# A change to a kernel

A Trainium2 kernel in raw Bass. Each change is traced through the code before it is run; then its result is given, and at the end why.

## The inputs

From the reference program:

~~~python
kernel_name = 'mk_cond_seq_d4_seqx_r8_7ae296'
~~~

The reference program's inputs, by name, type and shape:

~~~text
x: float32 [32, 128, 144]
cond_1152: float32 [32, 144]
L0_cond_g1: float32 [1]
L0_cond_g2: float32 [1]
L0_cond_qkv_w: float32 [432, 144]
L0_cond_qkv_b: float32 [432]
L0_cond_qg: float32 [1]
L0_cond_kg: float32 [1]
L0_cond_proj_w: float32 [144, 144]
L0_cond_proj_b: float32 [144]
L0_cond_fc1_w: float32 [576, 144]
L0_cond_fc1_b: float32 [576]
L0_cond_fc2_w: float32 [144, 576]
L0_cond_fc2_b: float32 [144]
L0_cond_ada_w: float32 [864, 144]
L0_cond_ada_b: float32 [864]
L1_cond_w_qkv: float32 [144, 432]
L1_cond_b_qkv: float32 [432]
L1_cond_w_proj: float32 [144, 144]
L1_cond_b_proj: float32 [144]
L1_cond_w_fc1: float32 [144, 576]
L1_cond_b_fc1: float32 [576]
L1_cond_w_fc2: float32 [576, 144]
L1_cond_b_fc2: float32 [144]
L1_cond_w_ada: float32 [144, 864]
L1_cond_b_ada: float32 [864]
L2_cond_qkv_w: float32 [144, 432]
L2_cond_qkv_b: float32 [432]
L2_cond_out_w: float32 [144, 144]
L2_cond_out_b: float32 [144]
L2_cond_w1: float32 [144, 576]
L2_cond_b1: float32 [576]
L2_cond_w2: float32 [576, 144]
L2_cond_b2: float32 [144]
L2_cond_ada_w: float32 [144, 864]
L2_cond_ada_b: float32 [864]
L3_cond_qkv_w: float32 [144, 432]
L3_cond_qkv_b: float32 [432]
L3_cond_proj_w: float32 [144, 144]
L3_cond_proj_b: float32 [144]
L3_cond_fc1_w: float32 [144, 576]
L3_cond_fc1_b: float32 [576]
L3_cond_fc2_w: float32 [576, 144]
L3_cond_fc2_b: float32 [144]
L3_cond_ada_w: float32 [144, 864]
L3_cond_ada_b: float32 [864]
~~~

## The kernel

This version passes the check below. Parts that the changes do not touch are left out, as marked.

~~~python
from contextlib import ExitStack
import concourse.bass as bass
from concourse import mybir
F32 = mybir.dt.float32
BF16 = mybir.dt.bfloat16
ALU = mybir.AluOpType
ACT = mybir.ActivationFunctionType
AX_X = mybir.AxisListType.X
LAYERS = 4
KINDS = "aaat"
SEQS, TOK, DIM = 32, 128, 144
HEADS = 16
# ... lines 13 to 18 left out
GB = 4
GT = GB * TOK
GROUPS = SEQS // GB
QKM = 96
QKT = 2 * DIM // QKM
FCT = 5
# ... lines 25 to 31 left out
CHUNKS = HEADS // CH
STEPS = GB * CHUNKS
AHEAD = 3 * CHUNKS
# ... lines 35 to 53 stand in the diff
    flips = ["T1_0", "T1_1"] if nxt else []
    qk = ["QK0", "QK1", "QK2"] if nxt == "a" else []
    tok = ["Q0", "Q1", "Q2", "Q3"] if nxt == "t" else []
    vals = ["V0", "V1"] if nxt == "a" else []
    maxT = ["mT0", "mT1"] if nxt == "a" else []
    if this is None:
        return flips + qk + tok + vals + maxT
    if this == "a":
        start = ["mT2", "mT3"] + flips + qk[:1] + ["OD0"] + qk[1:] + ["OD1"]
# ... lines 63 to 69 stand in the diff
    bank = LIN_BANK[use]
    same = [name for name in order[:order.index(use)] if LIN_BANK[name] == bank]
    if same:
        return same[-1], 0
    if this is None:
        return None, 0
# ... lines 76 to 84 stand in the diff
    "t1_done": 2, "t2_done": 2,
    "h1_ready_act": 4, "h1_ready_dve": 4, "h2_ready_act": 4, "h2_ready_dve": 4,
    "qk_done": QKT, "qk_taken": QKT, "qk_high": QKT, "qk_mid": QKT, "qk_low": QKT,
    "v_done": 2, "v_ready": 2,
    "score_done": STEPS, "max_done": STEPS, "max_high": GB, "max_low": GB,
    "mT_done": GB, "mT_copied": GB,
    "st_done": STEPS, "exp_done": STEPS, "pv_done": STEPS,
    "o_copied": GB, "o_tok_done": GB, "o_recip": GB, "o_normed": GB, "o_flip_done": GB, "oT_ready": GB,
    "proj_done": 2, "proj_gated": 2, "x_attn": 2,
    "fc1_done": 2 * FCT, "gelu_ready": 2 * FCT, "fc2_done": 2, "mlp_gated": 2, "x_mlp": 2,
    "mods1": 2, "mods2": 2,
    "tok_done": GB, "tok_ready": GB, "tok_prod": GB, "tok_scores": GB, "tok_max": GB, "tok_less": GB,
# ... lines 97 to 99 left out
}
PER_GROUP_DMA = {"parts_stored": 3, "stack_loaded": 6, "m_loaded0": 2, "m_loaded1": 2, "m_loaded2": 2,
                 "m_loaded3": 2, "gates_loaded": 2,
# ... lines 103 to 108 stand in the diff
        self.seqs = range(h * n, (h + 1) * n)
        self.here = slice(h * n, (h + 1) * n)
        self.tokens = slice(h * n * TOK, (h + 1) * n * TOK)
# ... lines 112 to 117 left out
class Group:
    def __init__(self, base, reg=None):
        self.base, self.reg = base, reg
    def plus(self, n):
        return Group(self.base + n, self.reg)
    def times(self, n, more=0):
        whole = self.base * n + more
        return whole if self.reg is None else self.reg * n + whole
    @property
    def is_first(self):
        return self.reg is None and self.base == 0
    def in_layer(self, n):
        if self.reg is None:
            return (self.base % GROUPS) * n
        return self.reg * n + (self.base % GROUPS) * n
def blocks_kernel(nc, t, out):
    ctx = ExitStack()
    with ctx:
        def sb(name, shape, dt=F32):
            return ctx.enter_context(nc.sbuf_tensor(name, shape, dt))
# ... lines 138 to 140 left out
        w_h = [sb(f"w_h{l}", [128, W_COLS]) for l in range(LAYERS)]
        w_h_rem = [sb(f"w_h_rem{l}", [128, W_COLS], BF16) for l in range(LAYERS)]
        w_o = [sb(f"w_o{l}", [128, DIM]) for l in range(LAYERS)]
        w_o_rem = [sb(f"w_o_rem{l}", [REM + 1, DIM]) for l in range(LAYERS)]
        w_f2 = [sb(f"w_f2{l}", [128, FCT, DIM]) for l in range(LAYERS)]
        mod_main = sb("mod_main", [128, LAYERS, 4, SEQS])
        mod_rem = sb("mod_rem", [REM_ROWS, LAYERS, 4, SEQS])
# ... lines 148 to 159 left out
        hT = [sb(f"hT{i}", [128, GT]) for i in range(2)]
# ... lines 161 to 186 left out
        gelu = sb("gelu", [128, FCT, GT])
# ... lines 188 to 195 left out
        mod_last = norm2[0:REM, :].rearrange("p (l i b) -> p l i b", l=LAYERS, i=4)
# ... lines 197 to 204 left out
        tok_less = p_room[:, n0:2 * n0].rearrange("p (i n) -> p i n", i=2)
        tok_o = p_room[:, 2 * n0:2 * n0 + 4 * DIM].rearrange("p (i n) -> p i n", i=4)
# ... lines 207 to 212 stand in the diff
        c_exp_rem = sb("c_exp_rem", [REM, 2, SEQS])
        silu = sb("silu", [128, SEQS])
        silu_rem = sb("silu_rem", [REM + 1, SEQS])
        w_ada = [q_room[:, l * 6 * DIM:(l + 1) * 6 * DIM] for l in range(LAYERS)]
        flat = gelu[:, :, :].rearrange("p t n -> p (t n)")
        gate_rows = flat[0:SEQS, 0:LAYERS * 2 * DIM].rearrange("b (l n) -> b l n", l=LAYERS)
        w_ada_rem = [raw_room[0:REM + 1, l * 6 * DIM:(l + 1) * 6 * DIM] for l in range(LAYERS - 1)]
        w_ada_rem.append(flat[0:REM + 1, LAYERS * 2 * DIM:(LAYERS * 2 + 6) * DIM])
        w_stage = [k_room[:, l * W_COLS:(l + 1) * W_COLS] for l in range(LAYERS)]
# ... lines 222 to 233 left out
        gates_dram = nc.dram_tensor("gates_dram", [LAYERS, 2, SEQS, DIM], F32, kind="Internal").ap()
        mix_dram = nc.dram_tensor("mix_dram", [GB, HEADS, TOK, HD], F32, kind="Internal").ap()
        S = {name: ctx.enter_context(nc.semaphore(name)) for name in [*PER_GROUP, *PER_GROUP_DMA]}
        setup = {name: ctx.enter_context(nc.semaphore("set_" + name)) for name in (
            "x", "weights_first", "weights", "stage_clear", "staged", "split", "c", "ada0", "ada1", "ada2", "ada3", "gain", "const", "ones",
            "clear", "c_exp", "silu", "mods_done", "mods_kept", "gates_kept", "gates_stored", "picks", "carrier", "out")}
        block = ctx.enter_context(nc.Block())
        def need(eng, name, group, k, ago=0):
            unit = 1 if name in PER_GROUP else 16
            if name in TOKEN_ONLY:
                group = group.plus(-FIRST_TOKEN_GROUP)
            n = PER_GROUP[name] if name in PER_GROUP else PER_GROUP_DMA[name]
            value = group.times(unit * n, unit * (n * (1 - ago) + k + 1))
            if group.reg is None and value <= 0:
                return
            eng.wait_ge(S[name], value)
        def start_with(eng, names):
            for name in names:
                eng.sem_inc(S[name], PER_GROUP[name] if name in PER_GROUP else 16 * PER_GROUP_DMA[name])
        def layers(eng, body):
            for l in range(LAYERS):
# ... lines 255 to 260 stand in the diff
            return ("v_done", 1) if kinds[0] == "a" else ("tok_done", GB - 1)
        @block.sync
        def _(eng):
# ... lines 264 to 266 left out
            for l in range(LAYERS):
# ... lines 268 to 274 left out
            eng.wait_ge(setup["gates_kept"], LAYERS)
# ... lines 276 to 283 left out
            def load_stack(J):
                for i, (part, ready) in enumerate(((part_high, "qk_high"), (part_mid, "qk_mid"),
# ... lines 286 to 316 left out
            def load_max(J, b):
                need(eng, "mT_copied", J, b)
# ... lines 319 to 321 left out
            first = Group(0)
            load_gates(first, 0)
            load_stack(first)
            load_max(first, 0)
            load_max(first, 1)
            def body(G, l, nxt):
                if KINDS[l] == "a":
                    load_max(G, 2)
                    load_max(G, 3)
                else:
                    for b in range(GB):
                        mix(G, b)
                if nxt is not None and KINDS[nxt] == "a":
                    load_stack(G.plus(1))
                    load_max(G.plus(1), 0)
                    load_max(G.plus(1), 1)
                need(eng, "x_mlp", G, 1)
                eng.sem_inc(setup["carrier"], 1)
                if l == LAYERS - 1:
                    at = G.in_layer(GB)
                    eng.dma_start(out[bass.ds(at, GB)].rearrange("b t d -> t b d"), x[:, bass.ds(at, GB), :])\
                       .then_inc(setup["out"], 16)
                if nxt is not None:
                    load_gates(G.plus(1), nxt)
            layers(eng, body)
            eng.wait_ge(setup["out"], 16 * GROUPS)
        @block.gpsimd
        def _(eng):
# ... lines 350 to 374 left out
            def mods_of(J, l, i):
                need(eng, ("h1_ready_act", "h2_ready_act")[i], J, 3, ago=1)
                need(eng, ("h1_ready_dve", "h2_ready_dve")[i], J, 3, ago=1)
# ... lines 378 to 383 left out
            def rstd_of(J, i, h=0):
                piece = Piece(i, h)
                need(eng, ("n1_var", "n2_var")[i], J, piece.var + 2)
                need(eng, ("n1_ready", "n2_ready")[i], J, piece.normed, ago=1)
                eng.tensor_tensor(rstd[i][:, piece.here], var[i][:, piece.here], neg_half[:, piece.here], ALU.pow)\
                   .then_inc(S[("n1_rstd", "n2_rstd")[i]], 1)
# ... lines 390 to 407 left out
            eng.wait_ge(setup["mods_kept"], 2 * LAYERS + 1)
            eng.wait_ge(setup["const"], CONSTS)
# ... lines 410 to 424 stand in the diff
                mods_of(G, l, 1)
                if nxt and KINDS[nxt] == "a":
                    lows(G.plus(1))
                rstd_of(G, 1, 0)
# ... lines 429 to 438 stand in the diff
                eng.dma_start(x[:, h * n:(h + 1) * n, :], t["x"][h * n:(h + 1) * n].rearrange("b t d -> t b d"))\
                   .then_inc(setup["x"], 16)
            eng.dma_start(part_of[:, :], t["part_of"]).then_inc(setup["staged"], 16)
            eng.wait_ge(setup["stage_clear"], 1)
            for l in range(LAYERS):
# ... lines 444 to 449 left out
                eng.dma_start(w_h[l][:, :], t[f"h_w{l}"][0:128, :]).then_inc(done, 16)
# ... lines 451 to 456 left out
            eng.activation(c_exp[:, 0, :], cT[:, :], ACT.Exp, scale=-1.0).then_inc(setup["c_exp"], 1)
            eng.activation(c_exp_rem[:, 0, :], cT_rem[0:REM, :], ACT.Exp, scale=-1.0)\
               .then_inc(setup["c_exp"], 1)
            for l in range(LAYERS):
# ... lines 461 to 466 stand in the diff
                name, k = h_read_by(i, kinds)
                need(eng, name, J, k, ago=1)
                need(eng, ("h1_parts", "h2_parts")[i], J, (3, 7)[i], ago=1)
                bank = lin[LIN_BANK[("T1_0", "T2_0")[i]]]
                for b in range(2):
                    eng.activation(hT_last[i][:, b * TOK:(b + 1) * TOK], bank[0:REM_ROWS, b * 256 + TOK:(b + 1) * 256],
                                   ACT.Identity, bias=mods_rem[i][:, 0, b:b + 1],
                                   scale=mods_rem[i][:, 1, b:b + 1])\
                       .then_inc(S[("h1_ready_act", "h2_ready_act")[i]], 1)
                for b in range(2):
                    eng.activation(hT[i][:, b * TOK:(b + 1) * TOK], bank[:, b * 256:b * 256 + TOK], ACT.Identity,
                                   bias=mods[i][:, 0, b:b + 1], scale=mods[i][:, 1, b:b + 1])\
                       .then_inc(S[("h1_ready_act", "h2_ready_act")[i]], 1)
# ... lines 480 to 482 left out
            def head_norms(J):
# ... lines 484 to 486 left out
                eng.activation(norm_y[:, 0, :], norm_t[:, 0, :], ACT.Exp, scale=-0.5)\
                   .then_inc(S["norm_exp"], 1)
            def high(J, l, T):
# ... lines 490 to 497 left out
                eng.activation(part_high[:, T, :], src, ACT.Copy).then_inc(S["qk_high"], 1)
            def values(J, h):
# ... lines 500 to 503 left out
                eng.activation(v_aug[:, 2 * h:2 * h + 2, :, 0:HD],
                               bank[:, 0:2 * DIM].rearrange("p (b h d) -> p b h d", b=2, d=HD), ACT.Copy)\
                   .then_inc(S["v_ready"], 1)
            def copy_max(J, b):
                need(eng, "mT_done", J, b)
                need(eng, f"m_loaded{b}", J, 1, ago=1)
                eng.activation(max_T[:, b, :], lin_b[LIN_BANK[f"mT{b}"]][0:2 * HEADS, 0:TOK], ACT.Copy)\
                   .then_inc(S["mT_copied"], 1)
# ... lines 512 to 518 left out
            def copy_oT(G, b):
                need(eng, "o_flip_done", G, b)
                if b == 0:
                    need(eng, "proj_done", G, 1, ago=1)
                bank = lin[LIN_BANK[f"OD{b}"]]
                eng.activation(oT_rem[0:REM, b * TOK:(b + 1) * TOK], bank[0:REM, TOK:2 * TOK], ACT.Copy)
                eng.activation(oT[:, b * TOK:(b + 1) * TOK], bank[:, 0:TOK], ACT.Copy).then_inc(S["oT_ready"], 1)
            def token_qkv(J, b):
                need(eng, "tok_done", J, b)
                need(eng, "tok_weighted", J, b, ago=1)
                eng.activation(tok_qkv[:, b, :], lin[LIN_BANK[f"Q{b}"]][:, 0:3 * DIM], ACT.Copy)\
                   .then_inc(S["tok_ready"], 1)
            def token_exp(J, b):
                need(eng, "tok_less", J, b)
                eng.activation(tok_e[:, b % 2, :], tok_less[:, b % 2, :], ACT.Exp, scale=float(HD) ** -0.5)\
                   .then_inc(S["tok_exp"], 1)
            eng.wait_ge(setup["gates_stored"], 16)
            eng.wait_ge(setup["ones"], ONES)
            eng.wait_ge(setup["const"], CONSTS)
            first = Group(0)
            modulated(first, 0)
            for T in range(QKT):
                squares(first, T)
            head_norms(first)
            for T in range(QKT):
                high(first, 0, T)
            values(first, 0)
# ... lines 546 to 552 stand in the diff
                    if i >= PBUFS:
                        need(eng, "pv_done", G, i - PBUFS)
                    else:
                        need(eng, "pv_done", G, i - PBUFS + STEPS, ago=1)
                    eng.activation(probs[:, i % PBUFS, :], st_bank[i % 2][:, :], ACT.Exp, scale=float(HD) ** -0.5)\
                       .then_inc(S["exp_done"], 1)
                    if i == 5:
                        copy_max(G, 3)
                    if i == 7 and nxt is not None:
                        modulated(G.plus(1), 0, kinds)
                    if i in (9, 11, 13) and kinds[1] == "a":
                        if nxt == 0:
                            squares(G.plus(1), (i - 9) // 2)
                        else:
                            high(G.plus(1), nxt, (i - 9) // 2)
                    if i >= 6 and i % 4 == 2:
# ... lines 569 to 581 stand in the diff
                    copy_oT(G, 0)
                    copy_oT(G, 1)
                    if nxt is not None:
                        modulated(G.plus(1), 0, kinds)
# ... lines 586 to 593 stand in the diff
                        for T in range(QKT):
                            high(G.plus(1), 0, T)
                elif kinds[1] == "t":
                    for b in range(GB):
                        token_qkv(G.plus(1), b)
                for h in range(2):
                    half = slice(h * GT // 2, (h + 1) * GT // 2)
                    need(eng, "fc2_done", G, h, ago=1)
                    for T in range(FCT):
# ... lines 603 to 610 stand in the diff
                elif kinds[1] == "t":
                    token_exp(G.plus(1), 0)
                    token_exp(G.plus(1), 1)
            layers(eng, body)
        @block.vector
        def _(eng):
            start_with(eng, ("h1_parts", "h2_parts", "n1_stats", "n1_aggr", "n1_var", "n1_ready", "n2_stats", "n2_aggr", "n2_var",
                             "n2_ready", "h1_ready_dve", "h2_ready_dve", "qk_taken", "qk_mid", "max_done",
                             "max_high", "max_low", "o_recip", "o_normed", "proj_gated", "x_attn",
                             "mlp_gated", "x_mlp", "tok_prod", "tok_scores", "tok_max", "tok_less", "tok_sum",
                             "tok_recip", "tok_values", "tok_normed", "qk_rest", "norm_max", "norm_y2", "norm_t", "norm_y", "qk_scaled"))
            eng.memset(k_room[:, :], 0.0).then_inc(setup["stage_clear"], 1)
# ... lines 623 to 628 stand in the diff
            eng.tensor_scalar(c_exp_rem[:, 1, :], c_exp_rem[:, 0, :], 1.0, None, ALU.add).then_inc(setup["silu"], 1)
            eng.memset(silu_rem[:, :], 1.0).then_inc(setup["silu"], 1)
# ... lines 631 to 646 left out
            for l in range(LAYERS):
# ... lines 648 to 659 left out
            eng.wait_ge(setup["staged"], 16 * (1 + 3 * LAYERS))
            for l in range(LAYERS):
# ... lines 662 to 679 left out
            eng.wait_ge(setup["mods_done"], LAYERS + 1)
            eng.tensor_copy(mod_rem[:, :, :, :].rearrange("p l i b -> p (l i b)"), lin[0][0:REM_ROWS, :])\
               .then_inc(setup["mods_kept"], 1)
            eng.wait_ge(setup["split"], 7 * LAYERS)
            eng.memset(k_room[:, :].bitcast(BF16), -1.0).then_inc(setup["ones"], 1)
            eng.wait_ge(setup["mods_kept"], 2 * LAYERS + 1)
            def stand_alone(eng):
                eng.sem_inc(setup["carrier"], 1)
# ... lines 688 to 694 stand in the diff
                stand_alone(eng)
                for b in piece.seqs:
# ... lines 697 to 716 left out
            def normalise(J, l, i, h=0):
                pre, piece = ("n1", "n2")[i], Piece(i, h)
                need(eng, pre + "_rstd", J, piece.rstd)
                need(eng, ("t1_done", "t2_done")[i], J, 1 if i == 0 else h, ago=1)
                for b in piece.seqs:
                    src = x[:, bass.ds(J.in_layer(GB) + b, 1), :].rearrange("p o d -> p (o d)")
                    if l == 0:
                        ins = eng.tensor_scalar(normed[i][:, b, :], src, rstd[i][:, b:b + 1], None, ALU.mult)
                    else:
                        ins = eng.tensor_scalar(normed[i][:, b, :], src, moments[i][:, b, 0:1], rstd[i][:, b:b + 1],
                                                ALU.subtract, ALU.mult)
                    ins.then_inc(S[pre + "_ready"], 1)
                need(eng, pre + "_ready", J, piece.normed)
                n = len(piece.seqs)
                eng.tensor_copy(normed_last[i][:, piece.here, :].rearrange("p b (o n) -> p b o n", n=REM),
                                normed[i][:, piece.here, 128:DIM].rearrange("p b (o n) -> p b o n", o=1)
                                .broadcast_to([128, n, COPIES, REM])).then_inc(S[pre + "_ready"], 1)
            def modulated(J, i, kinds="aa"):
                need(eng, ("mods1", "mods2")[i], J, 1)
                need(eng, ("t1_done", "t2_done")[i], J, 1)
                name, k = h_read_by(i, kinds)
                need(eng, name, J, k, ago=1)
                ready = S[("h1_ready_dve", "h2_ready_dve")[i]]
                bank = lin[LIN_BANK[("T1_1", "T2_1")[i]]]
# ... lines 741 to 745 left out
                for b in range(2, 4):
                    c = (b - 2) * 256
                    eng.tensor_scalar(hT[i][:, b * TOK:(b + 1) * TOK], bank[:, c:c + TOK],
                                      mods[i][:, 1, b:b + 1], mods[i][:, 0, b:b + 1], ALU.mult, ALU.add)\
                       .then_inc(ready, 1)
            def last_parts(J, i, h=0):
                done, other, piece = ("h1_parts", "h2_parts")[i], ("h2_parts", "h1_parts")[i], Piece(i, h)
                k, tok = piece.parts, piece.tokens
                if i == 0 or h == 0:
                    need(eng, ("h1_ready_act", "h2_ready_act")[i], J, 1)
                if i == 0 or h == 1:
                    need(eng, ("h1_ready_dve", "h2_ready_dve")[i], J, 1)
                if i == 1 and h == 0:
                    need(eng, "fc1_done", J, 2 * FCT - 1, ago=1)
                eng.tensor_copy(hT_rem[i][0:BIAS_ROW, tok], hT_last[i][0:BIAS_ROW, tok])
                eng.tensor_copy(hT_rem[i][MID_ROW:REM_ROWS, tok], hT_last[i][MID_ROW:REM_ROWS, tok])\
# ... lines 762 to 765 left out
                eng.tensor_tensor(h_rest[MID_ROW:REM_ROWS, tok], hT_last[i][MID_ROW:REM_ROWS, tok],
                                  hT_rem[i][MID_ROW:REM_ROWS, tok], ALU.subtract).then_inc(S[done], 1)
                need(eng, done, J, k + 1)
                eng.tensor_copy(hT_rem[i][MID_ROW:REM_ROWS, tok], h_rest[MID_ROW:REM_ROWS, tok])\
                   .then_inc(S[done], 1)
                need(eng, done, J, k + 2)
                eng.tensor_tensor(hT_rem[i][LOW_ROW:REM_ROWS, tok], h_rest[LOW_ROW:REM_ROWS, tok],
                                  hT_rem[i][LOW_ROW:REM_ROWS, tok], ALU.subtract).then_inc(S[done], 1)
# ... lines 774 to 803 left out
            def mid(J, l, T):
                need(eng, "qk_high", J, T)
# ... lines 806 to 822 left out
            def maximum(J, i):
                b, c = divmod(i, CHUNKS)
                need(eng, "score_done", J, i)
                if c == 0:
                    need(eng, "max_low", J, b, ago=1)
                eng.tensor_reduce(maxima[:, b, CH * c:CH * c + CH],
                                  score_bank[i % 2][:, :].rearrange("p (h k) -> p h k", h=CH), AX_X, ALU.max)\
                   .then_inc(S["max_done"], 1)
# ... lines 831 to 837 left out
            def divide(G, b):
                need(eng, "o_tok_done", G, b)
                o = o_bank[b % 2][:, :].rearrange("p (h r) -> p h r", r=32)
                if b >= 2:
                    need(eng, "o_normed", G, b - 2)
                    need(eng, "o_flip_done", G, b - 2)
                else:
                    need(eng, "o_normed", G, b + 2, ago=1)
                    need(eng, "o_flip_done", G, b + 2, ago=1)
                eng.reciprocal(o_recip[:, b % 2, :].rearrange("p (h r) -> p h r", r=1), o[:, :, HD:HD + 1])\
                   .then_inc(S["o_recip"], 1)
                need(eng, "o_recip", G, b)
                eng.tensor_tensor(o_tok[:, b % 2, :].rearrange("p (h d) -> p h d", d=HD), o[:, :, 0:HD],
                                  o_recip[:, b % 2, :].rearrange("p (h r) -> p h r", r=1)
                                  .broadcast_to([128, HEADS, HD]), ALU.mult).then_inc(S["o_normed"], 1)
            def residual(G, h, which):
                done, gated_name, x_name, use = (
                    ("proj_done", "proj_gated", "x_attn", "PJ"), ("fc2_done", "mlp_gated", "x_mlp", "M"))[which]
                need(eng, done, G, h)
                if h == 0 and which == 0:
                    need(eng, "gates_loaded", G, 1)
                if which == 0:
                    need(eng, "x_mlp", G, h, ago=1)
                    need(eng, "n1_ready", G, GB - 1)
                else:
                    need(eng, "x_attn", G, h)
                    need(eng, "n2_ready", G, Piece(1, h).normed)
                eng.tensor_tensor(gated[:, h, :], lin[LIN_BANK[f"{use}{h}"]][:, 0:2 * DIM],
                                  gates[:, which, 2 * h:2 * h + 2, :].rearrange("p b n -> p (b n)"), ALU.mult)\
                   .then_inc(S[gated_name], 1)
                need(eng, gated_name, G, h)
                xs = x[:, bass.ds(G.in_layer(GB) + 2 * h, 2), :].rearrange("p b n -> p (b n)")
                eng.tensor_tensor(xs, xs, gated[:, h, :], ALU.add).then_inc(S[x_name], 1)
            def token_scores(J, b):
                need(eng, "tok_ready", J, b)
# ... lines 873 to 916 left out
                                  .broadcast_to([128, HEADS, HD]), ALU.mult).then_inc(S["tok_normed"], 1)
            eng.wait_ge(setup["x"], 64)
# ... lines 919 to 926 stand in the diff
            fit(first)
            for T in range(QKT):
                mid(first, 0, T)
            for i in range(AHEAD):
# ... lines 931 to 937 stand in the diff
                    for i in range(AHEAD, STEPS):
# ... lines 939 to 946 stand in the diff
                    divide(G, 0)
                    if take:
                        take(J, nxt, 0)
                        take(J, nxt, 1)
# ... lines 951 to 961 stand in the diff
                    token_values(G, 0)
# ... lines 963 to 971 stand in the diff
                        last_parts(J, 0)
                    residual(G, 0, 0)
# ... lines 974 to 992 stand in the diff
                elif kinds[1] == "t":
# ... lines 994 to 1000 stand in the diff
                             "pv_done", "o_tok_done", "o_flip_done", "proj_done", "fc1_done", "fc2_done",
                             "tok_done", "norm_done", "spread_done"))
            def bank_of(use, J, this, nxt):
                before, turns = use_before(use, this, nxt)
                if before is not None:
                    _, name, k = LIN_USES[before]
                    need(eng, name, J, k, ago=(use in OF_NEXT) - (before in OF_NEXT) + turns)
                return lin[LIN_BANK[use]]
            eng.wait_ge(setup["silu"], 7)
            for l in range(LAYERS):
# ... lines 1011 to 1023 left out
            eng.wait_ge(setup["mods_kept"], 2 * LAYERS)
            eng.matmul(lin[0][0:REM_ROWS, :], copier[:, :], mod_last[:, :, :, :].rearrange("p l i b -> p (l i b)"),
                       start=True, stop=True).then_inc(setup["mods_done"], 1)
            def flip_rows(J, i, h, **turn):
                use = ("T1_", "T2_")[i] + str(h)
                need(eng, ("n1_ready", "n2_ready")[i], J, Piece(i, 0 if i == 0 else h).ready)
                bank = bank_of(use, J, **turn)
                for b in (0, 1):
                    src = normed[i][:, 2 * h + b, :]
                    eng.transpose(bank[:, b * 256:b * 256 + TOK], src[:, 0:128], ident[:, :])
                    ins = eng.transpose(bank[0:REM_ROWS, b * 256 + TOK:(b + 1) * 256],
                                        normed_last[i][:, 2 * h + b, :], ident[:, :])
                ins.then_inc(S[("t1_done", "t2_done")[i]], 1)
            def queries_keys(J, l, T, **turn):
                if T == 0:
                    need(eng, "h1_ready_act", J, 3)
                    need(eng, "h1_ready_dve", J, 3)
                bank = bank_of(f"QK{T}", J, **turn)[0:QKM, :]
                cols = slice(W_QK + T * QKM, W_QK + (T + 1) * QKM)
                eng.matmul(bank, w_h[l][:, cols], hT[0][:, :], start=True, stop=False)
# ... lines 1044 to 1047 left out
            def head_norms(J):
                need(eng, "exp_done", J, STEPS - 1, ago=1)
# ... lines 1050 to 1061 left out
            def values(J, l, h, **turn):
                bank = bank_of(f"V{h}", J, **turn)
                for b in range(2):
                    tok = slice((2 * h + b) * TOK, (2 * h + b + 1) * TOK)
                    o = bank[:, b * DIM:(b + 1) * DIM]
                    cols = slice(W_V, W_V + DIM)
                    eng.matmul(o, hT[0][:, tok], w_h[l][:, cols], start=True, stop=False)
                    ins = eng.matmul(o, hT_rem[0][:, tok], w_h_rem[l][:, cols], start=False, stop=True)
                ins.then_inc(S["v_done"], 1)
            def scores(J, i):
# ... lines 1072 to 1078 left out
                tok = slice(b * TOK, (b + 1) * TOK)
                for j in range(CH):
                    h = CH * c + j
                    ins = eng.matmul(score_bank[i % 2][:, j * TOK:(j + 1) * TOK], q_stack[0:SCORE_ROWS, h, tok],
                                     k_stack[0:SCORE_ROWS, h, tok], start=True, stop=True)
                ins.then_inc(S["score_done"], 1)
            def flip_max(J, b, **turn):
                need(eng, "max_low", J, b)
                bank_of(f"mT{b}", J, **turn)
# ... lines 1088 to 1090 left out
            def shifted_scores(G, i):
# ... lines 1092 to 1094 left out
                if i >= 2:
                    need(eng, "exp_done", G, i - 2)
                else:
                    need(eng, "exp_done", G, i - 2 + STEPS, ago=1)
                tok = slice(b * TOK, (b + 1) * TOK)
                for j in range(CH):
                    h = CH * c + j
                    ins = eng.matmul(st_bank[i % 2][:, j * TOK:(j + 1) * TOK], k_stack[:, h, tok],
                                     q_stack[:, h, tok], start=True, stop=True)
                ins.then_inc(S["st_done"], 1)
            def weighted_values(G, i):
                b, c = divmod(i, CHUNKS)
                need(eng, "exp_done", G, i)
                if c == 0:
                    need(eng, "v_ready", G, b // 2)
# ... lines 1110 to 1124 left out
            def flip_o(G, b, **turn):
# ... lines 1126 to 1131 left out
                bank = bank_of(f"OD{b}", G, **turn)
# ... lines 1133 to 1135 left out
            def token_qkv(J, l, b, **turn):
                if b == 0:
                    need(eng, "h1_ready_act", J, 3)
                    need(eng, "h1_ready_dve", J, 3)
                bank = bank_of(f"Q{b}", J, **turn)
                tok = slice(b * TOK, (b + 1) * TOK)
                eng.matmul(bank[:, 0:3 * DIM], hT[0][:, tok], w_h[l][:, 0:3 * DIM], start=True, stop=False)
                if b == 0:
                    need(eng, "h1_parts", J, 3)
                eng.matmul(bank[:, 0:3 * DIM], hT_rem[0][:, tok], w_h_rem[l][:, 0:3 * DIM], start=False, stop=True)\
                   .then_inc(S["tok_done"], 1)
            def project(G, l, h, **turn):
                need(eng, "oT_ready", G, 2 * h + 1)
                bank = bank_of(f"PJ{h}", G, **turn)
                for b in range(2):
                    tok = slice((2 * h + b) * TOK, (2 * h + b + 1) * TOK)
                    o = bank[:, b * DIM:(b + 1) * DIM]
                    eng.matmul(o, oT[:, tok], w_o[l][:, :], start=True, stop=False)
                    ins = eng.matmul(o, oT_rem[:, tok], w_o_rem[l][:, :], start=False, stop=True)
                ins.then_inc(S["proj_done"], 1)
            def up(G, l, h, **turn):
                tok = slice(h * GT // 2, (h + 1) * GT // 2)
                def product(T, w, act, **flags):
                    cols = slice(W_F1 + T * 128, W_F1 + T * 128 + FCM[T])
# ... lines 1160 to 1171 stand in the diff
            def down(G, l, b, **turn):
                h = b // 2
                if b % 2 == 0:
                    bank_of(f"M{h}", G, **turn)
                o = lin[LIN_BANK[f"M{h}"]][:, (b % 2) * DIM:(b % 2 + 1) * DIM]
                for T in range(FCT):
                    if b % 2 == 0:
                        need(eng, "gelu_ready", G, h * FCT + T)
                    k = 128 if T < FCT - 1 else FCM[T] + 1
                    ins = eng.matmul(o, gelu[0:k, T, b * TOK:(b + 1) * TOK], w_f2[l][0:k, T, :], start=T == 0,
                                     stop=T == FCT - 1)
                if b % 2:
                    ins.then_inc(S["fc2_done"], 1)
            eng.wait_ge(setup["weights_first"], 16 * 5)
            eng.wait_ge(setup["split"], 7 * LAYERS)
            eng.wait_ge(setup["clear"], 1)
            eng.wait_ge(setup["mods_kept"], 2 * LAYERS + 1)
            eng.wait_ge(setup["gates_kept"], LAYERS)
            eng.wait_ge(setup["ones"], ONES)
# ... lines 1191 to 1193 left out
            first = Group(0)
            flip_rows(first, 0, 0, **start)
            flip_rows(first, 0, 1, **start)
            for T in range(QKT):
                queries_keys(first, 0, T, **start)
            head_norms(first)
            spread_norms(first)
            values(first, 0, 0, **start)
            values(first, 0, 1, **start)
            for i in range(AHEAD):
                scores(first, i)
            flip_max(first, 0, **start)
            flip_max(first, 1, **start)
            def body(G, l, nxt):
                J = G.plus(1)
                turn = dict(this=KINDS[l], nxt=None if nxt is None else KINDS[nxt])
                this, nxt_kind = turn["this"], turn["nxt"]
                if this == "a":
                    flip_max(G, 2, **turn)
                    for i in range(STEPS + LAG):
                        if i < STEPS:
                            shifted_scores(G, i)
                            if i + AHEAD < STEPS:
                                scores(G, i + AHEAD)
# ... lines 1218 to 1221 left out
                        if i == 6 and nxt is not None:
                            flip_rows(J, 0, 0, **turn)
                            flip_rows(J, 0, 1, **turn)
# ... lines 1225 to 1236 left out
                else:
                    flip_o(G, 0, **turn)
                    flip_o(G, 1, **turn)
                    if nxt is not None:
                        flip_rows(J, 0, 0, **turn)
                        flip_rows(J, 0, 1, **turn)
                    project(G, l, 0, **turn)
# ... lines 1244 to 1252 stand in the diff
                    for b in range(GB):
# ... lines 1254 to 1279 stand in the diff
            layers(eng, body)
def kernel(**inputs):
# ... lines 1282 to 1321 left out
~~~

## The check

Each version is built for the chip and then run in the instruction-level simulator with its race detector on. The run must end, and the outputs must be finite and agree with the reference within bounds. A version can fail by a data race, a semaphore race, a deadlock, NaN or inf, wrong values, a read of memory that it has not written, or a refusal by the build. The simulator fills memory that was never written with NaN and refuses most reads of bytes that still belong to an earlier tile.

## Change 1, to the kernel above

~~~diff
--- before.py
+++ after.py
@@ -35,19 +35,18 @@
 LAG = 2
 PBUFS = 4
 LIN_USES = {
-    "mT2": (0, "mT_copied", 2), "mT3": (1, "mT_copied", 3),
     "T1_0": (0, "h1_ready_act", 3), "T1_1": (1, "h1_ready_dve", 3),
     "QK0": (1, "qk_taken", 0), "QK1": (1, "qk_taken", 1), "QK2": (0, "qk_taken", 2),
     "OD0": (0, "oT_ready", 0), "OD1": (1, "oT_ready", 1), "PJ0": (0, "proj_gated", 0),
-    "OD2": (1, "oT_ready", 2), "V0": (0, "v_ready", 0), "T2_0": (1, "h2_ready_act", 3),
-    "OD3": (0, "oT_ready", 3), "PJ1": (0, "proj_gated", 1), "V1": (1, "v_ready", 1),
-    "Q0": (0, "tok_ready", 0), "Q1": (1, "tok_ready", 1), "Q2": (0, "tok_ready", 2), "Q3": (1, "tok_ready", 3),
-    "M0": (1, "mlp_gated", 0), "T2_1": (0, "h2_ready_dve", 3), "M1": (1, "mlp_gated", 1),
-    "mT0": (0, "mT_copied", 0), "mT1": (0, "mT_copied", 1),
+    "OD2": (1, "oT_ready", 2), "V0": (0, "v_ready", 0), "OD3": (1, "oT_ready", 3), "PJ1": (1, "proj_gated", 1),
+    "T2_0": (0, "h2_ready_act", 3), "V1": (1, "v_ready", 1),
+    "Q0": (1, "tok_ready", 0), "Q1": (0, "tok_ready", 1), "Q2": (1, "tok_ready", 2), "Q3": (0, "tok_ready", 3),
+    "T2_1": (1, "h2_ready_dve", 3), "M0": (0, "mlp_gated", 0), "M1": (0, "mlp_gated", 1),
+    "mT0": (1, "mT_copied", 0), "mT1": (1, "mT_copied", 1), "mT2": (1, "mT_copied", 2), "mT3": (1, "mT_copied", 3),
 }
 for _h in range(2):
     for _T in range(FCT):
-        LIN_USES[f"F{_h}{_T}"] = (_T % 2, "gelu_ready", _h * FCT + _T)
+        LIN_USES[f"F{_h}{_T}"] = ((_T + _h) % 2, "gelu_ready", _h * FCT + _T)
 LIN_BANK = {name: use[0] for name, use in LIN_USES.items()}
 OF_NEXT = {"T1_0", "T1_1", "QK0", "QK1", "QK2", "Q0", "Q1", "Q2", "Q3", "V0", "V1", "mT0", "mT1"}
 def uses_of(this, nxt):
@@ -63,7 +62,7 @@
     else:
         start = ["OD0", "OD1"] + flips
     hidden = [[f"F{h}{T}" for T in range(FCT)] for h in range(2)]
-    return (start + ["PJ0", "OD2"] + vals[:1] + ["T2_0", "OD3", "PJ1"] + vals[1:] + tok + hidden[0] + ["M0", "T2_1"]
+    return (start + ["PJ0", "OD2"] + vals[:1] + ["OD3", "PJ1", "T2_0"] + vals[1:] + tok + hidden[0] + ["T2_1", "M0"]
             + hidden[1] + ["M1"] + maxT)
 def use_before(use, this, nxt):
     order = uses_of(this, nxt)
@@ -76,9 +75,10 @@
     return [name for name in uses_of("a", this) if LIN_BANK[name] == bank][-1], 1
 W_QK, W_V, W_F1 = 0, 2 * DIM, 3 * DIM
 W_COLS = 3 * DIM + HIDDEN
-ONES = 5 + 1
+ONES = 6 + 1
 CONSTS = 4 + 1 + QKM // HEADS + 2 + 1 + 1
 PER_GROUP = {
+    "exp_table": 1, "gelu_table": 1,
     "n1_stats": GB, "n1_aggr": GB, "n1_var": 3, "n1_rstd": 1, "n1_ready": GB + 1,
     "n2_stats": GB, "n2_aggr": GB, "n2_var": 6, "n2_rstd": 2, "n2_ready": GB + 2,
     "h1_parts": 4, "h2_parts": 8,
@@ -103,6 +103,7 @@
                  "mixed_stored": 4, "mixed0": 1, "mixed1": 1, "mixed2": 1, "mixed3": 1}
 TOKEN_ONLY = {name for name in [*PER_GROUP, *PER_GROUP_DMA] if name.startswith(("tok_", "mixed"))}
 FIRST_TOKEN_GROUP = KINDS.index("t") * GROUPS
+GELU = [ACT.Gelu_apprx_tanh, ACT.Gelu_apprx_tanh, ACT.Gelu_apprx_tanh, ACT.Gelu]
 class Piece:
     def __init__(self, i, h):
         n = GB if i == 0 else GB // 2
@@ -207,6 +208,7 @@
         n1 = 2 * n0 + 4 * DIM
         tok_small = p_room[:, n1:n1 + 6 * HEADS].rearrange("p (i n) -> p i n", i=6)
         mixed = o_room[:, 0:GB * DIM].rearrange("p (b n) -> p b n", b=GB)
+        table_use = sb("table_use", [1, 3])
         cT = sb("cT", [128, SEQS])
         cT_rem = sb("cT_rem", [REM + 1, SEQS])
         c_exp = sb("c_exp", [128, 2, SEQS])
@@ -255,6 +257,13 @@
                 with eng.Fori(0, GROUPS - 1) as g:
                     body(Group(l * GROUPS, g), l, l)
                 body(Group(l * GROUPS + GROUPS - 1), l, l + 1 if l + 1 < LAYERS else None)
+        def layers_from_after_next(eng, body):
+            for l in range(LAYERS):
+                with eng.Fori(0, GROUPS - 2) as g:
+                    body(Group(l * GROUPS, g), l, l, l)
+                following = l + 1 if l + 1 < LAYERS else None
+                body(Group(l * GROUPS + GROUPS - 2), l, l, following)
+                body(Group(l * GROUPS + GROUPS - 1), l, following, following)
         def h_read_by(i, kinds):
             if i == 1:
                 return "fc1_done", 2 * FCT - 1
@@ -410,15 +419,15 @@
             first = Group(0)
             mods_of(first, 0, 0)
             rstd_of(first, 0)
+            rstd_of(first.plus(1), 0)
             eng.memset(q_room[:, :], 0.0).then_inc(setup["clear"], 1)
             lows(first)
-            def body(G, l, nxt):
+            def body(G, l, nxt, after):
                 if KINDS[l] == "t":
                     weight(G, 0)
                     weight(G, 1)
                 if nxt is not None:
                     mods_of(G.plus(1), nxt, 0)
-                    rstd_of(G.plus(1), 0)
                 if KINDS[l] == "t":
                     weight(G, 2)
                     weight(G, 3)
@@ -429,10 +438,12 @@
                 rstd_of(G, 1, 1)
                 if nxt == 0:
                     lows(G.plus(1))
-            layers(eng, body)
+                if after is not None:
+                    rstd_of(G.plus(2), 0)
+            layers_from_after_next(eng, body)
         @block.scalar
         def _(eng):
-            start_with(eng, ("h1_ready_act", "h2_ready_act", "qk_high", "v_ready", "mT_copied", "exp_done",
+            start_with(eng, ("exp_table", "gelu_table", "h1_ready_act", "h2_ready_act", "qk_high", "v_ready", "mT_copied", "exp_done",
                              "o_copied", "oT_ready", "gelu_ready", "tok_ready", "tok_exp", "qk_sq", "norm_ln", "norm_exp"))
             for h in range(4):
                 n = SEQS // 4
@@ -461,6 +472,10 @@
                 eng.wait_ge(setup["mods_done"], l + 1)
                 eng.activation(gate_rows[:, l, :], mod_banks[l][1][0:SEQS, 0:2 * DIM], ACT.Copy if l else ACT.Tanh)\
                    .then_inc(setup["gates_kept"], 1)
+            def first_use(name, G, func):
+                need(eng, name, G, 0, ago=1)
+                k = ("exp_table", "gelu_table").index(name)
+                eng.activation(table_use[:, 1 + k:2 + k], table_use[:, 0:1], func).then_inc(S[name], 1)
             def modulated(J, i, kinds="aa"):
                 need(eng, ("mods1", "mods2")[i], J, 1)
                 need(eng, ("t1_done", "t2_done")[i], J, 0)
@@ -546,7 +561,7 @@
             values(first, 1)
             copy_max(first, 0)
             copy_max(first, 1)
-            def exponentials(G, nxt, kinds):
+            def exponentials(G, l, nxt, kinds):
                 copy_max(G, 2)
                 for i in range(STEPS):
                     need(eng, "st_done", G, i)
@@ -569,13 +584,16 @@
                         copy_o(G, (i - 6) // 4)
                     if i >= 10 and i % 4 == 2:
                         copy_oT(G, (i - 10) // 4)
+                if nxt != 0:
+                    first_use("gelu_table", G, GELU[l])
                 copy_o(G, 3)
             def body(G, l, nxt):
                 kinds = KINDS[l] + (KINDS[nxt] if nxt is not None else "-")
                 if KINDS[l] == "a":
-                    exponentials(G, nxt, kinds)
+                    exponentials(G, l, nxt, kinds)
                     if nxt == 0:
                         head_norms(G.plus(1))
+                        first_use("gelu_table", G, GELU[l])
                 else:
                     token_exp(G, 2)
                     token_exp(G, 3)
@@ -586,8 +604,8 @@
                 copy_oT(G, 2)
                 if kinds[1] == "a":
                     values(G.plus(1), 0)
+                copy_oT(G, 3)
                 modulated(G, 1)
-                copy_oT(G, 3)
                 if kinds[1] == "a":
                     values(G.plus(1), 1)
                     if nxt == 0:
@@ -603,8 +621,8 @@
                         need(eng, "fc1_done", G, h * FCT + T)
                         m = FCM[T]
                         eng.activation(gelu[0:m, T, half], lin[LIN_BANK[f"F{h}{T}"]][0:m, 0:GT // 2],
-                                       ACT.Gelu if l == LAYERS - 1 else ACT.Gelu_apprx_tanh)\
-                           .then_inc(S["gelu_ready"], 1)
+                                       GELU[l]).then_inc(S["gelu_ready"], 1)
+                first_use("exp_table", G, ACT.Exp)
                 if kinds[1] == "a":
                     copy_max(G.plus(1), 0)
                     copy_max(G.plus(1), 1)
@@ -623,6 +641,7 @@
             for buf in (hT_rem[0], hT_rem[1], oT_rem):
                 eng.memset(buf[:, :], 1.0).then_inc(setup["ones"], 1)
             eng.memset(gelu[64:128, FCT - 1, :], 1.0).then_inc(setup["ones"], 1)
+            eng.memset(table_use[:, :], 0.0).then_inc(setup["ones"], 1)
             eng.memset(v_aug[:, :, :, :], 1.0).then_inc(setup["ones"], 1)
             eng.wait_ge(setup["c_exp"], 2)
             eng.tensor_scalar(c_exp[:, 1, :], c_exp[:, 0, :], 1.0, None, ALU.add).then_inc(setup["silu"], 1)
@@ -688,7 +707,7 @@
             def statistics(J, l, i, h=0):
                 pre, piece = ("n1", "n2")[i], Piece(i, h)
                 if i == 0:
-                    need(eng, "x_mlp", J, 1, ago=2)
+                    need(eng, "x_mlp", J, 1, ago=3)
                 else:
                     need(eng, "x_attn", J, h)
                 need(eng, pre + "_ready", J, piece.normed, ago=1)
@@ -919,8 +938,10 @@
             first = Group(0)
             statistics(first, 0, 0)
             normalise(first, 0, 0)
+            statistics(first.plus(1), 0, 0)
             modulated(first, 0)
             last_parts(first, 0)
+            normalise(first.plus(1), 0, 0)
             for T in range(QKT):
                 raw(first, T)
             head_norms(first)
@@ -931,7 +952,7 @@
                 maximum(first, i)
                 if i % CHUNKS == CHUNKS - 1:
                     split_max(first, i // CHUNKS)
-            def body(G, l, nxt):
+            def body(G, l, nxt, after):
                 J = G.plus(1)
                 kinds = KINDS[l] + (KINDS[nxt] if nxt is not None else "-")
                 if kinds[0] == "a":
@@ -939,8 +960,6 @@
                         maximum(G, i)
                     split_max(G, GB - 1)
                     if nxt is not None:
-                        statistics(J, nxt, 0)
-                        normalise(J, nxt, 0)
                         modulated(J, 0, kinds)
                         last_parts(J, 0)
                     take = mid_or_raw if kinds[1] == "a" else None
@@ -951,11 +970,11 @@
                     divide(G, 1)
                     if take:
                         take(J, nxt, 2)
+                    divide(G, 2)
                     residual(G, 0, 0)
                     statistics(G, l, 1, 0)
-                    divide(G, 2)
+                    divide(G, 3)
                     normalise(G, l, 1, 0)
-                    divide(G, 3)
                     if nxt == 0:
                         head_norms(J)
                 else:
@@ -963,9 +982,6 @@
                     token_scores(G, 2)
                     token_values(G, 1)
                     token_scores(G, 3)
-                    if nxt is not None:
-                        statistics(J, nxt, 0)
-                        normalise(J, nxt, 0)
                     token_values(G, 2)
                     if nxt is not None:
                         modulated(J, 0, kinds)
@@ -974,19 +990,26 @@
                     statistics(G, l, 1, 0)
                     token_values(G, 3)
                     normalise(G, l, 1, 0)
+                residual(G, 1, 0)
                 last_parts(G, 1, 0)
-                residual(G, 1, 0)
                 statistics(G, l, 1, 1)
                 if nxt == 0:
                     fit(J)
                     for T in range(QKT):
                         mid(J, 0, T)
+                if after is not None:
+                    statistics(G.plus(2), after, 0)
                 normalise(G, l, 1, 1)
-                residual(G, 0, 1)
+                if kinds[1] == "a":
+                    maximum(J, 0)
+                    maximum(J, 1)
+                if after is not None:
+                    normalise(G.plus(2), after, 0)
                 modulated(G, 1)
                 last_parts(G, 1, 1)
+                residual(G, 0, 1)
                 if kinds[1] == "a":
-                    for i in range(AHEAD):
+                    for i in range(2, AHEAD):
                         maximum(J, i)
                         if i % CHUNKS == CHUNKS - 1:
                             split_max(J, i // CHUNKS)
@@ -994,7 +1017,7 @@
                     token_scores(J, 0)
                     token_scores(J, 1)
                 residual(G, 1, 1)
-            layers(eng, body)
+            layers_from_after_next(eng, body)
         @block.tensor
         def _(eng):
             start_with(eng, ("t1_done", "t2_done", "qk_done", "v_done", "score_done", "mT_done", "st_done",
@@ -1160,12 +1183,13 @@
                     return eng.matmul(lin[LIN_BANK[f"F{h}{T}"]][0:FCM[T], 0:GT // 2], w[:, cols], act[:, tok], **flags)
                 need(eng, ("h2_ready_act", "h2_ready_dve")[h], G, 3)
                 for T in range(FCT):
-                    if T != 1:
+                    if T != 1 or h:
                         bank_of(f"F{h}{T}", G, **turn)
                         product(T, w_h[l], hT[1], start=True, stop=False)
                     if T == 0:
-                        bank_of(f"F{h}1", G, **turn)
-                        product(1, w_h[l], hT[1], start=True, stop=False)
+                        if h == 0:
+                            bank_of(f"F{h}1", G, **turn)
+                            product(1, w_h[l], hT[1], start=True, stop=False)
                         need(eng, "h2_parts", G, Piece(1, h).parts + 3)
                     product(T, w_h_rem[l], hT_rem[1], start=False, stop=True).then_inc(S["fc1_done"], 1)
                     yield T
@@ -1244,9 +1268,9 @@
                     flip_o(G, 2, **turn)
                 if nxt_kind == "a":
                     values(J, nxt, 0, **turn)
-                flip_rows(G, 1, 0, **turn)
                 flip_o(G, 3, **turn)
                 project(G, l, 1, **turn)
+                flip_rows(G, 1, 0, **turn)
                 if nxt_kind == "a":
                     values(J, nxt, 1, **turn)
                 elif nxt_kind == "t":
@@ -1254,26 +1278,26 @@
                         token_qkv(J, nxt, b, **turn)
                 if nxt == 0:
                     spread_norms(J)
-                for T in up(G, l, 0, **turn):
-                    pass
-                down(G, l, 0, **turn)
-                down(G, l, 1, **turn)
-                flip_rows(G, 1, 1, **turn)
                 ahead = iter(range(AHEAD))
                 def some_scores(n):
                     if nxt_kind == "a":
                         for _ in range(n):
                             scores(J, next(ahead))
+                for T in up(G, l, 0, **turn):
+                    some_scores(T in (2, 3))
+                flip_rows(G, 1, 1, **turn)
+                down(G, l, 0, **turn)
+                some_scores(1)
+                down(G, l, 1, **turn)
+                some_scores(1)
                 for T in up(G, l, 1, **turn):
                     some_scores(1)
+                down(G, l, 2, **turn)
                 some_scores(1)
-                down(G, l, 2, **turn)
-                some_scores(2)
                 if nxt_kind == "a":
                     flip_max(J, 0, **turn)
-                some_scores(1)
                 down(G, l, 3, **turn)
-                some_scores(3)
+                some_scores(2)
                 if nxt_kind == "a":
                     flip_max(J, 1, **turn)
             eng.wait_ge(setup["weights"], 16 * 5 * (LAYERS - 1))
~~~

### Trace

1. The diff in order.
   - LIN_USES: new banks for mT0–mT3, OD3, PJ1, T2_0, T2_1, Q0–Q3, M0, M1 and F1x. uses_of puts OD3, PJ1 before T2_0, and T2_1 before M0.
   - ONES becomes 7; semaphores exp_table and gelu_table, list GELU and tile table_use [1,3] are new.
   - layers_from_after_next loops GROUPS-2 times, then two bodies stand alone.
   - gpsimd: rstd_of(·,0) runs two groups ahead.
   - scalar: first_use; copy_oT(3) before modulated(G,1).
   - vector: memset of table_use; statistics and normalise of n1 two groups ahead (ago=3); divide(2), divide(3), residual(1,0), residual(0,1), maximum(J,0) and maximum(J,1) move.
   - tensor: up's order for h=1, flip_rows(G,1,·) moved, scores spread anew.

2. Constants. Increments of "ones": k_room, hT_rem[0], hT_rem[1], oT_rem, gelu, table_use, v_aug = 7 = 6+1. The scalar queue waits `setup["ones"], ONES` before its first group, so table_use is written before first_use reads column 0. Outputs go to columns 1 and 2, ordered by `need(name, G, 0, ago=1)`: G=0 asks 1, which start_with gives. gelu_table fires once in each "a" body (in exponentials when nxt != 0, otherwise after head_norms), so its count keeps up. "t" bodies neither use nor wait on it. Gelu and Exp of 0 are finite, and the GELU list picks the same function for each layer as the old expression did.

3. Bank order, a→a. Bank 0: T1_0, QK2, OD0, PJ0, V0, T2_0, F00, F02, F04, M0, F11, F13, M1. Bank 1: mT2, mT3, T1_1, QK0, QK1, OD1, OD2, OD3, PJ1, V1, F01, F03, T2_1, F10, F12, F14, mT0, mT1. Is tensor issue in that order? It issues V0, flip_o(3), project 1, flip_rows(G,1,0), V1, up 0, flip_rows(G,1,1), down 0/1, up 1, down 2, mT0, down 3, mT1. mT0 comes before the second half of M1, but they are in different banks. Within each bank the orders agree.

4. Does bank 0 now lose a wait at T1_0? Its predecessor is M1 with ago = 1-0+1 = 2. For J=1 that asks mlp_gated 2*(1-1)+2 = 2, which the start value meets. The real earlier user in group 0 is V0, read by scalar's values(first,0). Tensor flips at i == 6. weighted_values(0) trails by LAG=2 and waits `need(eng, "v_ready", G, b // 2)`, and shifted scores wait exp_done, which scalar issues after values. V0's read is therefore over. For mT2, ago = 0-1+1 = 0 on mT1, right.

5. F banks in up. For h=0, T=0 opens F00 (bank 0), then F01 (bank 1); T=1 only adds the remainder. For h=1, `T != 1 or h` opens F11 at T=1, so it does not wait before F10 is finished. F11 follows M0 and waits mlp_gated 0 from residual(G,0,1). M0's two halves have disjoint columns and each accumulation closes before the next opens. The Trainium skill says first_mm clears bits and not data, so the first half survives.

6. Score count: AHEAD is 3*CHUNKS. One 512-column bank of 128-wide heads gives CH=4 if a score fills a bank, hence 12. New calls: 2+1+1+5+1+2 = 12; old: 5+1+2+1+3 = 12. range(True) is range(1).

7. Can tensor and vector block each other at the end of the body? Tensor issues scores(J,0) and scores(J,1) after T=2 and T=3 of up 0, needing the stack. The stack needs fit and mid when nxt == 0; vector runs these after statistics(G,1,1), which needs only project 1. lows follows rstd_of(G,1,1) on gpsimd, with no wait on rstd_of(G+2) ahead of it. Vector's maximum(J,0) and maximum(J,1) then free both score banks before modulated(G,1) waits for T2_1. down(0), then scores 2, needs max 0: done. down(1), scores 3, needs max 1: done. F10 needs modulated(G,1) and last_parts(G,1,1), both before residual(0,1). scores 4 needs max 2, issued after residual(0,1), whose fc2_done came with down(1). scores 10 and 11 need max 8 and 9, before residual(1,1). mT0 needs max_low 0, after max 3. No cycle.

8. Middle of the body. Vector: divide(2), residual(0,0), statistics, divide(3), normalise(G,1,0), residual(1,0), last_parts. V0 waits proj_gated 0. flip_o(2) stands before V0, and divide(2) needs o_flip_done 0, given early. flip_o(3) needs divide(3), now ahead of normalise. V1 waits proj_gated 1; residual(1,0) now precedes last_parts and needs only project 1. Scalar copies oT 3, then modulates T2_0: the order tensor makes them. The lines that issue o_tok_done for b=3 are left out; flip_o(3) must come after them in any case.

9. "t" body: OD0, OD1, T1_0, T1_1, PJ0, OD2, OD3, PJ1, T2_0. OD3 needs token_values(3), issued before normalise(G,1,0). At a→t, Q0 follows PJ1, Q1 follows T2_0, Q2 follows Q0, Q3 follows Q1; scalar runs modulated(G,1) before token_qkv. Closed.

10. Two groups ahead. Completion of x_mlp of group g is 2g+4 with the start value. For J=G+2, ago=3 asks 2(J-2)+2 = 2J-2, group J-3 = G-1: finished by the same queue. x of group J was last written eight groups back. moments[0] and var[0] are rewritten after `need(... "_ready", J, ..., ago=1)`, group G+1 normalised, which itself waited rstd. normed[0] waits t1_done of G+1, flipped in body G. residual waits n1_ready of its own group. Indices: g=5 gives in_layer 7; body 6 gives base 8, index 0 with the following layer; body 7 gives index 1; layer 3 ends with None twice.

11. Startup: tensor waits setup "clear", which gpsimd raises only after rstd_of(first.plus(1),0). Does that need tensor? statistics(1) is issued before modulated(first) and needs only normalise(0), whose t1_done wait is met by the start value. normalise(1) comes after modulated(first) and waits t1_done of group 0. No cycle.

12. Forecast: no fault was found. The riskiest new access is the early overwrite of normed[0] by normalise(G+2), closed by `need(eng, ("t1_done", "t2_done")[i], J, 1 if i == 0 else h, ago=1)`. What remains is possible aliasing of buffers in left-out lines. A pass is expected.

Verdict before the run: it passes the check (chance of passing: 83 in 100).

### Result

The version passed the check.

## Why change 1 passed

A near version deadlocked:

~~~text
DeadlockException: Deadlock detected!
simulate(): machine quiescent with 26 timeline(s) still parked — deadlock:
  Core 0: ACT waits for an instruction of its own.
  The program has branches, so an instruction said to be still to come may never run.
  Core 0: ACT is stuck at I-1588 (Activation, kernel.py:478): gelu_table (Sem101) is 1 and must be >= 8. ACT I-1588 (Activation, kernel.py:478) would add 1, but ACT is stuck a
~~~

From that version to this one:

~~~diff
--- before.py
+++ after.py
@@ -594,4 +594,5 @@
                     if nxt == 0:
                         head_norms(G.plus(1))
+                        first_use("gelu_table", G, GELU[l])
                 else:
                     token_exp(G, 2)
~~~

It could most easily have broken in the new counted semaphore `gelu_table`. `need(eng, name, G, 0, ago=1)` asks for G + 1, where `need` counts groups from the start of the kernel. `start_with` supplies 1, so every earlier group must have added 1.

In `exponentials` the call stands under `if nxt != 0:`. The scalar queue uses `layers` with GROUPS = 32 // 4 = 8, so layer 0 runs groups 0 to 6 with `nxt` 0 and group 7 with `nxt` 1. Groups 0 to 6 therefore get their increment only from `first_use("gelu_table", G, GELU[l])` after `head_norms(G.plus(1))`.

The near version lacks that line. Its first call comes at group 7, which asks 7 + 1 = 8 while only the start value stands. The message says so: "gelu_table (Sem101) is 1 and must be >= 8". Only ACT raises this semaphore, so it "waits for an instruction of its own". With the line, seven increments and the start value give 8.

Bodies of kind "t" neither wait on nor raise it, and that layer is last.

On a chip. No chip run of this version is shown, and a pass in the simulator leaves that open.

The trace in hindsight. The forecast was right. Step 2 decided it: "gelu_table fires once in each "a" body" names both call sites, one of them the line missing from the near version.

Step 1 is false in "new banks for mT0–mT3": `mT3` was in bank 1 before and stays there. Step 3 is false in "T1_0, QK2, OD0": `qk[:1] + ["OD0"] + qk[1:]` gives T1_0, OD0, QK2. Step 8 is false in "needs only project 1": `residual(G, 1, 0)` also waits on `x_mlp` and `n1_ready`, both raised earlier on its own queue. Step 7's "needs only project 1" for statistics omits the `n2_ready` wait, also its own queue's.

Steps 3, 4, 6, 7, 8 and 10 rested partly on left-out lines: the attention loop, `CH`, the waits in `scores`, the issue of `o_tok_done`, the `var` writes. The pass settles step 12's aliasing doubt for the simulator.

To carry over. When a change adds a semaphore whose wait value grows with the group number, count its increments on every branch of every layer, the branch for a repeated first layer included, up to each group that waits.
